# Finer-grained startup and tail of the raw Bass mixture-of-experts kernel: split first loads, shared first-tile work, activation warm-up, per-column final stores

A Trainium2 kernel in raw Bass, reviewed for correctness before it was run.

## The reference

~~~python
import numpy as np
import jax
import jax.numpy as jnp
def _softmax(x, axis=-1):
    return jax.nn.softmax(x, axis=axis)
def _gelu(x):
    return jax.nn.gelu(x, approximate=True)
def _silu(x):
    return jax.nn.silu(x)
def _sigmoid(x):
    return jax.nn.sigmoid(x)
def _layernorm(x, axis=-1, eps=1e-05):
    m = jnp.mean(x, axis=axis, keepdims=True)
    v = jnp.var(x, axis=axis, keepdims=True)
    return (x - m) / jnp.sqrt(v + eps)
def _scatter_add(tgt, idx, src, axis=0):
    return tgt.at[idx].add(src)
def _segment_sum(src, seg, n):
    return jax.ops.segment_sum(src, seg, n)
kernel_name = 'mk_cond_resid_d1_seqx_r4_d7d879'
def setup_inputs(seed: int=0):
    np.random.seed(seed)
    _w = jnp.asarray
    def _rec_inputs():
        import jax
        import jax.numpy as jnp
        _rk = jax.random.key(seed)
        x = -0.0005207 + 1.001 * jax.random.normal(jax.random.fold_in(_rk, 1), (16, 256, 256), jnp.float32)
        _lenS = 256 - jax.random.randint(jax.random.fold_in(_rk, 7), (16,), 0, max(1, 256 // 4) + 1, jnp.int32)
        _lenS2 = 256 - jax.random.randint(jax.random.fold_in(_rk, 8), (16,), 0, max(1, 256 // 4) + 1, jnp.int32)
        fside_Bx8_0 = jax.random.uniform(jax.random.fold_in(_rk, 11), (16, 8), jnp.float32, 0.0, 0.556406)
        condB_sharedgateprob = jax.random.uniform(jax.random.fold_in(_rk, 12), (16,), jnp.float32, 0.0, 0.794948)
        return (x, fside_Bx8_0, condB_sharedgateprob)
    x, fside_Bx8_0, condB_sharedgateprob = _rec_inputs()
    def _L0_cond_setup():
        import jax, jax.numpy as jnp
        import numpy as np
        E, B, S, D, F = (8, 2, 256, 256, 1024)
        key = jax.random.key(seed)
        ks = jax.random.split(key, 9)
        sc_d = 1.0 / np.sqrt(D)
        sc_f = 1.0 / np.sqrt(F)
        hidden_states = jax.random.normal(ks[0], (B, S, D), dtype=jnp.float32)
        gating_probs = jax.nn.softmax(jax.random.normal(ks[1], (B, E), dtype=jnp.float32), axis=-1)
        shared_gate_prob = jax.nn.sigmoid(jax.random.normal(ks[2], (B, 1), dtype=jnp.float32))
        Wg = jax.random.normal(ks[3], (E, D, F), dtype=jnp.float32) * sc_d
        Wu = jax.random.normal(ks[4], (E, D, F), dtype=jnp.float32) * sc_d
        Wd = jax.random.normal(ks[5], (E, F, D), dtype=jnp.float32) * sc_f
        Sg = jax.random.normal(ks[6], (D, F), dtype=jnp.float32) * sc_d
        Su = jax.random.normal(ks[7], (D, F), dtype=jnp.float32) * sc_d
        Sd = jax.random.normal(ks[8], (F, D), dtype=jnp.float32) * sc_f
        return {'hidden_states': hidden_states, 'gating_probs': gating_probs, 'shared_gate_prob': shared_gate_prob, 'Wg': Wg, 'Wu': Wu, 'Wd': Wd, 'Sg': Sg, 'Su': Su, 'Sd': Sd}
    _L0_cond_all = _L0_cond_setup()
    _L0_cond_in = {k: v for k, v in _L0_cond_all.items() if k in ('Wg', 'Wu', 'Wd', 'Sg', 'Su', 'Sd')}
    del _L0_cond_all
    return {'x': x, 'fside_Bx8_0': fside_Bx8_0, 'condB_sharedgateprob': condB_sharedgateprob, 'L0_cond_Wg': _L0_cond_in['Wg'], 'L0_cond_Wu': _L0_cond_in['Wu'], 'L0_cond_Wd': _L0_cond_in['Wd'], 'L0_cond_Sg': _L0_cond_in['Sg'], 'L0_cond_Su': _L0_cond_in['Su'], 'L0_cond_Sd': _L0_cond_in['Sd']}
def reference(x, fside_Bx8_0, condB_sharedgateprob, L0_cond_Wg, L0_cond_Wu, L0_cond_Wd, L0_cond_Sg, L0_cond_Su, L0_cond_Sd):
    import jax
    import jax.numpy as jnp
    def _L0_cond_ref(hidden_states, gating_probs, shared_gate_prob, Wg, Wu, Wd, Sg, Su, Sd):
        import jax, jax.numpy as jnp
        import numpy as np
        E, B, S, D, F = (8, 2, 256, 256, 1024)
        h = hidden_states
        g = jnp.einsum('bsd,edf->ebsf', h, Wg)
        u = jnp.einsum('bsd,edf->ebsf', h, Wu)
        expert_outs = jnp.einsum('ebsf,efd->ebsd', jax.nn.silu(g) * u, Wd)
        expert_output = jnp.einsum('be,ebsd->bsd', gating_probs, expert_outs)
        shared = jnp.einsum('bsf,fd->bsd', jax.nn.silu(h @ Sg) * (h @ Su), Sd)
        sg = shared_gate_prob[:, :, None]
        return (1.0 - sg) * expert_output + sg * shared
    x = x + _L0_cond_ref(x, fside_Bx8_0, condB_sharedgateprob[:, None], L0_cond_Wg, L0_cond_Wu, L0_cond_Wd, L0_cond_Sg, L0_cond_Su, L0_cond_Sd)
    return x
_drawn_inputs = setup_inputs
def setup_inputs(seed=0):
    import zlib
    import numpy as np
    out = dict(_drawn_inputs(seed))
    spreads = {}
    factors = {}
    for name, (base, spread) in spreads.items():
        noise = np.random.default_rng([zlib.crc32(name.encode()), seed]).standard_normal(out[name].shape)
        drawn = base * np.exp(spread * noise) if base else spread * noise
        out[name] = jnp.asarray(drawn.astype(out[name].dtype))
    for name, factor in factors.items():
        out[name] = (out[name] * factor).astype(out[name].dtype)
    return out
~~~

## The kernel before

This version passed the check below.

~~~python
from contextlib import ExitStack
import concourse.bass as bass
from concourse import mybir
F32 = mybir.dt.float32
F32R = mybir.dt.float32r
ALU = mybir.AluOpType
ACT = mybir.ActivationFunctionType
P = 128
TOKENS = 512
S_BUFS = 2
H_BUFS = 4
def moe_kernel(nc, xT, w, probs, shared_gate, out):
    TILES, _, DC, _ = xT.shape
    EXPERTS, CHUNKS, _, W_COLS = w.shape
    BATCH, ROUTED = probs.shape
    D = DC * P
    HALVES = BATCH // TILES
    SEQ = TOKENS // HALVES
    assert EXPERTS == ROUTED + 1 and W_COLS == 3 * D and TILES % 2 == 0 and HALVES * TILES == BATCH
    UNITS = TILES * CHUNKS
    PAIRS = (TILES - 2) // 2
    FREED = 2
    with ExitStack() as ctx:
        def sb(name, shape, dt=F32):
            return ctx.enter_context(nc.sbuf_tensor(name, shape, dt))
        def sem(name):
            return ctx.enter_context(nc.semaphore(name))
        acc = sb("acc", [P, TILES, DC, TOKENS])
        x_hi = sb("x_hi", [P, TILES, DC, TOKENS], F32R)
        x_lo = sb("x_lo", [P, TILES, DC, TOKENS], F32R)
        w_raw = sb("w_raw", [P, CHUNKS, W_COLS])
        w_hi = sb("w_hi", [P, CHUNKS, W_COLS], F32R)
        w_lo = sb("w_lo", [P, CHUNKS, W_COLS], F32R)
        silu = sb("silu", [P, S_BUFS, TOKENS])
        h = sb("h", [P, S_BUFS, TOKENS])
        h_hi = sb("h_hi", [P, H_BUFS, TOKENS], F32R)
        h_lo = sb("h_lo", [P, H_BUFS, TOKENS], F32R)
        probs_sb = sb("probs_sb", [P, BATCH, ROUTED])
        shared_sb = sb("shared_sb", [P, BATCH])
        routed_part = sb("routed_part", [P, BATCH])
        coef = sb("coef", [P, EXPERTS * BATCH])
        gate_ps = ctx.enter_context(nc.psum_tensor("gate_ps", [P, 2, TOKENS], F32))
        up_ps = ctx.enter_context(nc.psum_tensor("up_ps", [P, 2, TOKENS], F32))
        down_ps = ctx.enter_context(nc.psum_tensor("down_ps", [P, 2, DC, TOKENS], F32))
        w_loaded = [sem(f"w_loaded{k}") for k in range(CHUNKS)]
        x_loaded = [sem(f"x_loaded{t}") for t in range(TILES)]
        gates_loaded = sem("gates_loaded")
        stored = sem("stored")
        w_hi_done = sem("w_hi_done")
        w_split = sem("w_split")
        x0_hi_done = sem("x0_hi_done")
        x0_split = sem("x0_split")
        x_hi_done = sem("x_hi_done")
        x_split = sem("x_split")
        gate_done = sem("gate_done")
        up_done = sem("up_done")
        down_done = sem("down_done")
        silu_done = sem("silu_done")
        prod_done = sem("prod_done")
        h_hi_done = sem("h_hi_done")
        h_split = sem("h_split")
        tile_added = sem("tile_added")
        coef_steps = sem("coef_steps")
        block = ctx.enter_context(nc.Block())
        @block.sync
        def _(sp):
            def load_weights(e, k):
                sp.dma_start(w_raw[:, k, :], w[e, k]).then_inc(w_loaded[k], 16)
            def load_tokens(t):
                sp.dma_start(acc[:, t], xT[t]).then_inc(x_loaded[t], 16)
            load_weights(0, 0)
            load_tokens(0)
            for k in range(1, CHUNKS):
                load_weights(0, k)
            for t in range(1, TILES):
                load_tokens(t)
            with sp.Fori(1, EXPERTS) as e:
                for k in range(CHUNKS):
                    sp.wait_ge(w_split, (e - 1) * CHUNKS + k + 1)
                    sp.dma_start(w_raw[:, k, :], w[bass.ds(e, 1), k, :, :].rearrange("a p c -> (a p) c")).then_inc(w_loaded[k], 16)
            with sp.Fori(0, TILES) as t:
                sp.wait_ge(tile_added, (EXPERTS - 1) * TILES + 1 + t)
                sp.dma_start(
                    out[bass.ds(t, 1)].rearrange("a p c n -> (a p) c n"),
                    acc[:, bass.ds(t, 1)].rearrange("p a c n -> p (a c) n"),
                ).then_inc(stored, 16)
            sp.wait_ge(stored, 16 * TILES)
        @block.gpsimd
        def _(pool):
            pool.dma_start(probs_sb[:], probs.partition_broadcast(P)).then_inc(gates_loaded, 16)
            pool.dma_start(shared_sb[:], shared_gate.partition_broadcast(P)).then_inc(gates_loaded, 16)
            for t in range(1, TILES):
                pool.wait_ge(x_loaded[t], 16)
                nc.gpsimd.tensor_copy(x_hi[:, t], acc[:, t]).then_inc(x_hi_done, 1)
                pool.wait_ge(x_hi_done, t)
                nc.gpsimd.tensor_tensor(x_lo[:, t], acc[:, t], x_hi[:, t].bitcast(F32), ALU.subtract).then_inc(x_split, 1)
        @block.tensor
        def _(pe):
            def product(out_ps, hi, lo, pairs):
                n = len(pairs)
                for i, (cols, k, moving_hi, moving_lo) in enumerate(pairs):
                    nc.tensor.matmul(out_ps, hi[:, k, cols], moving_hi, start=(i == 0), stop=False)
                    nc.tensor.matmul(out_ps, hi[:, k, cols], moving_lo, start=False, stop=False)
                    last = nc.tensor.matmul(out_ps, lo[:, k, cols], moving_hi, start=False, stop=(i == n - 1))
                return last
            def tile_x(t):
                if isinstance(t, int):
                    return [(x_hi[:, t, c, :], x_lo[:, t, c, :]) for c in range(DC)]
                return [
                    tuple(x[:, bass.ds(t, 1), c, :].rearrange("p a n -> p (a n)") for x in (x_hi, x_lo))
                    for c in range(DC)
                ]
            def gate_up(T, k, x, wait_banks=True):
                pe.wait_ge(w_split, w_ready(T, k))
                for ps, column0, done, used in ((gate_ps, 0, gate_done, silu_done), (up_ps, D, up_done, prod_done)):
                    if wait_banks:
                        pe.wait_ge(used, T * CHUNKS + k - 1)
                    pairs = [
                        (slice(column0 + c * P, column0 + (c + 1) * P), k, x[c][0], x[c][1]) for c in range(DC)
                    ]
                    product(ps[:, k % 2, :], w_hi, w_lo, pairs).then_inc(done, 1)
            def w_ready(T, k):
                return ready[0] * CHUNKS + k + 1
            ready = [0]
            def down(T, k, parity):
                pe.wait_ge(h_split, T * CHUNKS + k + 1)
                for c in range(DC):
                    cols = slice(2 * D + c * P, 2 * D + (c + 1) * P)
                    o = down_ps[:, parity, c, :]
                    hh, hl = h_hi[:, k % H_BUFS, :], h_lo[:, k % H_BUFS, :]
                    nc.tensor.matmul(o, w_hi[:, k, cols], hh, start=(k == 0), stop=False)
                    nc.tensor.matmul(o, w_hi[:, k, cols], hl, start=False, stop=False)
                    last = nc.tensor.matmul(o, w_lo[:, k, cols], hh, start=False, stop=(k == CHUNKS - 1))
                last.then_inc(down_done, 1)
            def tile(T, parity, x, following, wait_x=None, wait_added=True, next_expert=None):
                for k in range(CHUNKS):
                    down(T, k, parity)
                    if k < CHUNKS - 2:
                        gate_up(T, k + 2, x)
                    elif following is not None:
                        if k == CHUNKS - 2 and wait_x is not None:
                            pe.wait_ge(x_split, wait_x)
                        if k == CHUNKS - 2 and wait_added:
                            pe.wait_ge(tile_added, T)
                        if next_expert is not None:
                            ready[0] = next_expert
                        gate_up(T + 1, k + 2 - CHUNKS, following)
            def pairs_of(e):
                ready[0] = e
                with pe.Fori(0, PAIRS) as q:
                    t = 2 * q + 1
                    T = e * TILES + t
                    xs = [tile_x(t), tile_x(t + 1), tile_x(t + 2)]
                    tile(T, 1, xs[0], xs[1], wait_x=t + 1)
                    tile(T + 1, 0, xs[1], xs[2], wait_x=t + 2)
            last_t = TILES - 1
            pe.wait_ge(x0_split, 1)
            gate_up(0, 0, tile_x(0), wait_banks=False)
            gate_up(0, 1, tile_x(0), wait_banks=False)
            tile(0, 0, tile_x(0), tile_x(1), wait_x=1, wait_added=False)
            with pe.Fori(0, EXPERTS - 1) as e:
                pairs_of(e)
                tile(e * TILES + last_t, 1, tile_x(last_t), tile_x(0), next_expert=e + 1)
                tile((e + 1) * TILES, 0, tile_x(0), tile_x(1))
            pairs_of(EXPERTS - 1)
            tile((EXPERTS - 1) * TILES + last_t, 1, tile_x(last_t), None)
        @block.scalar
        def _(act):
            def split_weights(e, k, down_unit=None):
                act.wait_ge(w_loaded[k], (e + 1) * 16)
                if down_unit is not None:
                    act.wait_ge(down_done, down_unit + 1)
                nc.scalar.copy(w_hi[:, k, :], w_raw[:, k, :]).then_inc(w_hi_done, 1)
            def unit(T, k, first=False):
                n = T * CHUNKS + k
                act.wait_ge(gate_done, n + 1)
                if not (first and k < S_BUFS):
                    act.wait_ge(prod_done, n + 1 - S_BUFS)
                nc.scalar.activation(silu[:, k % S_BUFS, :], gate_ps[:, k % 2, :], ACT.Silu).then_inc(silu_done, 1)
                act.wait_ge(prod_done, n + 1)
                if not (first and k < H_BUFS):
                    act.wait_ge(down_done, n + 1 - H_BUFS)
                nc.scalar.copy(h_hi[:, k % H_BUFS, :], h[:, k % S_BUFS, :]).then_inc(h_hi_done, 1)
            def tile(T, first=False, splits=None):
                for k in range(CHUNKS):
                    unit(T, k, first)
                    if splits is not None:
                        splits(k)
            def late_splits(e, T_last):
                def at(k):
                    c = k + CHUNKS - FREED
                    if c < CHUNKS:
                        split_weights(e, c, None if T_last is None else T_last * CHUNKS + c)
                return at
            def early_splits(e, T_last):
                def at(k):
                    c = k - FREED
                    if c >= 0:
                        split_weights(e, c, T_last * CHUNKS + c)
                return at
            def pairs_of(e):
                with act.Fori(0, PAIRS) as q:
                    T = e * TILES + 2 * q + 1
                    tile(T)
                    tile(T + 1)
            last_t = TILES - 1
            split_weights(0, 0)
            act.wait_ge(x_loaded[0], 16)
            nc.scalar.copy(x_hi[:, 0], acc[:, 0]).then_inc(x0_hi_done, 1)
            for k in range(1, CHUNKS - FREED):
                split_weights(0, k)
            tile(0, first=True, splits=late_splits(0, None))
            with act.Fori(0, EXPERTS - 1) as e:
                pairs_of(e)
                T_last = e * TILES + last_t
                tile(T_last, splits=early_splits(e + 1, T_last))
                tile(T_last + 1, splits=late_splits(e + 1, T_last))
            pairs_of(EXPERTS - 1)
            tile((EXPERTS - 1) * TILES + last_t)
        @block.vector
        def _(dve):
            def split_weights(e, k):
                dve.wait_ge(w_hi_done, e * CHUNKS + k + 1)
                nc.vector.tensor_tensor(w_lo[:, k, :], w_raw[:, k, :], w_hi[:, k, :].bitcast(F32), ALU.subtract).then_inc(w_split, 1)
            def add_tile(T, t, parity, half, last=False):
                if half == 0:
                    dve.wait_ge(down_done, (T + 1) * CHUNKS)
                s = slice(half * SEQ, (half + 1) * SEQ)
                a = acc[:, t, :, s] if isinstance(t, int) else acc[:, bass.ds(t, 1), :, s].rearrange("p a c n -> p (a c) n")
                c = T * HALVES + half
                c = coef[:, c : c + 1] if isinstance(c, int) else coef[:, bass.ds(c, 1)]
                ins = nc.vector.scalar_tensor_tensor(a, down_ps[:, parity, :, s], c, a, ALU.mult, ALU.add)
                if half == HALVES - 1:
                    ins.then_inc(tile_added, 1)
            def unit(T, k, first=False, between=None):
                n = T * CHUNKS + k
                dve.wait_ge(up_done, n + 1)
                dve.wait_ge(silu_done, n + 1)
                if not (first and k < S_BUFS):
                    dve.wait_ge(h_split, n + 1 - S_BUFS)
                nc.vector.tensor_tensor(h[:, k % S_BUFS, :], silu[:, k % S_BUFS, :], up_ps[:, k % 2, :], ALU.mult).then_inc(prod_done, 1)
                if between is not None:
                    between()
                dve.wait_ge(h_hi_done, n + 1)
                nc.vector.tensor_tensor(
                    h_lo[:, k % H_BUFS, :], h[:, k % S_BUFS, :], h_hi[:, k % H_BUFS, :].bitcast(F32), ALU.subtract
                ).then_inc(h_split, 1)
            def tile(T, parity, previous=None, first=False, splits=None):
                for k in range(CHUNKS):
                    between = None
                    if previous is not None and 1 <= k <= HALVES:
                        def between(half=k - 1):
                            add_tile(T - 1, previous, 1 - parity, half)
                    unit(T, k, first, between)
                    if splits is not None:
                        splits(k)
            def late_splits(e):
                return lambda k: split_weights(e, k + CHUNKS - FREED) if k < FREED else None
            def early_splits(e):
                return lambda k: split_weights(e, k - FREED) if k >= FREED else None
            def pairs_of(e):
                with dve.Fori(0, PAIRS) as q:
                    T = e * TILES + 2 * q + 1
                    tile(T, 1, previous=2 * q)
                    tile(T + 1, 0, previous=2 * q + 1)
            last_t = TILES - 1
            split_weights(0, 0)
            dve.wait_ge(x0_hi_done, 1)
            nc.vector.tensor_tensor(x_lo[:, 0], acc[:, 0], x_hi[:, 0].bitcast(F32), ALU.subtract).then_inc(x0_split, 1)
            for k in range(1, CHUNKS - FREED):
                split_weights(0, k)
            dve.wait_ge(gates_loaded, 32)
            nc.vector.tensor_scalar(routed_part[:], shared_sb[:], -1.0, 1.0, ALU.mult, ALU.add).then_inc(coef_steps, 1)
            nc.vector.tensor_copy(coef[:, ROUTED * BATCH :], shared_sb[:]).then_inc(coef_steps, 1)
            dve.wait_ge(coef_steps, 2)
            for e in range(ROUTED):
                nc.vector.tensor_tensor(coef[:, e * BATCH : (e + 1) * BATCH], probs_sb[:, :, e], routed_part[:], ALU.mult).then_inc(coef_steps, 1)
            dve.wait_ge(coef_steps, 2 + ROUTED)
            tile(0, 0, first=True, splits=late_splits(0))
            dve.wait_ge(x_split, TILES - 1)
            with dve.Fori(0, EXPERTS - 1) as e:
                pairs_of(e)
                T_last = e * TILES + last_t
                tile(T_last, 1, previous=last_t - 1, splits=early_splits(e + 1))
                tile(T_last + 1, 0, previous=last_t, splits=late_splits(e + 1))
            pairs_of(EXPERTS - 1)
            T_last = (EXPERTS - 1) * TILES + last_t
            tile(T_last, 1, previous=last_t - 1)
            for half in range(HALVES):
                add_tile(T_last, last_t, 1, half)
def kernel(x, fside_Bx8_0, condB_sharedgateprob, L0_cond_Wg, L0_cond_Wu, L0_cond_Wd, L0_cond_Sg, L0_cond_Su, L0_cond_Sd):
    import numpy as np
    import concourse.bacc as bacc
    from concourse.bass_utils import run_bass_kernel_spmd
    batch, seq, d = x.shape
    routed, _, f = L0_cond_Wg.shape
    tiles, dc, chunks = batch * seq // TOKENS, d // P, f // P
    xT = np.ascontiguousarray(np.asarray(x).reshape(tiles, TOKENS, dc, P).transpose(0, 3, 2, 1))
    def up(a):
        return a.reshape(-1, dc, P, chunks, P).transpose(0, 3, 2, 1, 4).reshape(-1, chunks, P, d)
    def down(a):
        return a.reshape(-1, chunks, P, d)
    w = np.concatenate(
        [
            np.concatenate([up(np.asarray(g)), up(np.asarray(u)), down(np.asarray(dn))], axis=3)
            for g, u, dn in ((L0_cond_Wg, L0_cond_Wu, L0_cond_Wd), (L0_cond_Sg, L0_cond_Su, L0_cond_Sd))
        ]
    )
    arrays = {
        "xT": xT,
        "w": np.ascontiguousarray(w),
        "probs": np.ascontiguousarray(fside_Bx8_0),
        "shared_gate": np.ascontiguousarray(condB_sharedgateprob),
    }
    nc = bacc.Bacc("TRN2", target_bir_lowering=False, num_devices=1)
    args = [nc.dram_tensor(n, a.shape, mybir.dt.from_np(a.dtype), kind="ExternalInput").ap() for n, a in arrays.items()]
    out = nc.dram_tensor("outT", xT.shape, F32, kind="ExternalOutput").ap()
    moe_kernel(nc, *args, out)
    r = run_bass_kernel_spmd(nc, [arrays], core_ids=[0])
    got = r.results[0]["outT"]
    return np.ascontiguousarray(got.transpose(0, 3, 2, 1)).reshape(batch, seq, d)
~~~

## The change

The change shortens the head and tail of the pipeline. The first weight chunk and first token tile arrive as smaller DMAs, VectorE and ScalarE share the hi/lo splitting, and TensorE starts the first gate product as soon as each piece is ready. A dummy Silu is issued while the first loads are in flight, and the coefficient arithmetic moves behind tile 0. At the end, the last up/gate product is issued earlier, and each 128-row column of the last tile is added and stored as soon as its sum completes.

~~~diff
--- before.py
+++ after.py
@@ -19,8 +19,11 @@
     assert EXPERTS == ROUTED + 1 and W_COLS == 3 * D and TILES % 2 == 0 and HALVES * TILES == BATCH
     UNITS = TILES * CHUNKS
     PAIRS = (TILES - 2) // 2
     FREED = 2
+    LEAD = 3
+    GATE = slice(0, D)
+    REST = slice(D, 3 * D)
     with ExitStack() as ctx:
         def sb(name, shape, dt=F32):
             return ctx.enter_context(nc.sbuf_tensor(name, shape, dt))
         def sem(name):
@@ -38,17 +41,22 @@
         probs_sb = sb("probs_sb", [P, BATCH, ROUTED])
         shared_sb = sb("shared_sb", [P, BATCH])
         routed_part = sb("routed_part", [P, BATCH])
         coef = sb("coef", [P, EXPERTS * BATCH])
+        warm = sb("warm", [P, 1])
         gate_ps = ctx.enter_context(nc.psum_tensor("gate_ps", [P, 2, TOKENS], F32))
         up_ps = ctx.enter_context(nc.psum_tensor("up_ps", [P, 2, TOKENS], F32))
         down_ps = ctx.enter_context(nc.psum_tensor("down_ps", [P, 2, DC, TOKENS], F32))
+        w0_gate_loaded = sem("w0_gate_loaded")
+        x0_loaded = [sem(f"x0_loaded{c}") for c in range(DC)]
         w_loaded = [sem(f"w_loaded{k}") for k in range(CHUNKS)]
-        x_loaded = [sem(f"x_loaded{t}") for t in range(TILES)]
+        x_loaded = [sem(f"x_loaded{t}") for t in range(1, TILES)]
         gates_loaded = sem("gates_loaded")
         stored = sem("stored")
         w_hi_done = sem("w_hi_done")
         w_split = sem("w_split")
+        w0_gate_hi_done = sem("w0_gate_hi_done")
+        w0_gate_split = sem("w0_gate_split")
         x0_hi_done = sem("x0_hi_done")
         x0_split = sem("x0_split")
         x_hi_done = sem("x_hi_done")
         x_split = sem("x_split")
@@ -59,39 +67,49 @@
         prod_done = sem("prod_done")
         h_hi_done = sem("h_hi_done")
         h_split = sem("h_split")
         tile_added = sem("tile_added")
+        last_sums = sem("last_sums")
+        last_added = sem("last_added")
         coef_steps = sem("coef_steps")
+        warm_set = sem("warm_set")
+        warmed = sem("warmed")
         block = ctx.enter_context(nc.Block())
         @block.sync
         def _(sp):
             def load_weights(e, k):
                 sp.dma_start(w_raw[:, k, :], w[e, k]).then_inc(w_loaded[k], 16)
             def load_tokens(t):
-                sp.dma_start(acc[:, t], xT[t]).then_inc(x_loaded[t], 16)
-            load_weights(0, 0)
-            load_tokens(0)
+                sp.dma_start(acc[:, t], xT[t]).then_inc(x_loaded[t - 1], 16)
+            sp.dma_start(acc[:, 0, 0, :], xT[0, :, 0, :]).then_inc(x0_loaded[0], 16)
+            sp.dma_start(w_raw[:, 0, GATE], w[0, 0, :, GATE]).then_inc(w0_gate_loaded, 16)
+            for c in range(1, DC):
+                sp.dma_start(acc[:, 0, c, :], xT[0, :, c, :]).then_inc(x0_loaded[c], 16)
+            sp.dma_start(w_raw[:, 0, REST], w[0, 0, :, REST]).then_inc(w_loaded[0], 16)
             for k in range(1, CHUNKS):
                 load_weights(0, k)
             for t in range(1, TILES):
                 load_tokens(t)
             with sp.Fori(1, EXPERTS) as e:
                 for k in range(CHUNKS):
                     sp.wait_ge(w_split, (e - 1) * CHUNKS + k + 1)
                     sp.dma_start(w_raw[:, k, :], w[bass.ds(e, 1), k, :, :].rearrange("a p c -> (a p) c")).then_inc(w_loaded[k], 16)
-            with sp.Fori(0, TILES) as t:
+            with sp.Fori(0, TILES - 1) as t:
                 sp.wait_ge(tile_added, (EXPERTS - 1) * TILES + 1 + t)
                 sp.dma_start(
                     out[bass.ds(t, 1)].rearrange("a p c n -> (a p) c n"),
                     acc[:, bass.ds(t, 1)].rearrange("p a c n -> p (a c) n"),
                 ).then_inc(stored, 16)
-            sp.wait_ge(stored, 16 * TILES)
+            for c in range(DC):
+                sp.wait_ge(last_added, c + 1)
+                sp.dma_start(out[TILES - 1, :, c, :], acc[:, TILES - 1, c, :]).then_inc(stored, 16)
+            sp.wait_ge(stored, 16 * (TILES - 1 + DC))
         @block.gpsimd
         def _(pool):
             pool.dma_start(probs_sb[:], probs.partition_broadcast(P)).then_inc(gates_loaded, 16)
             pool.dma_start(shared_sb[:], shared_gate.partition_broadcast(P)).then_inc(gates_loaded, 16)
             for t in range(1, TILES):
-                pool.wait_ge(x_loaded[t], 16)
+                pool.wait_ge(x_loaded[t - 1], 16)
                 nc.gpsimd.tensor_copy(x_hi[:, t], acc[:, t]).then_inc(x_hi_done, 1)
                 pool.wait_ge(x_hi_done, t)
                 nc.gpsimd.tensor_tensor(x_lo[:, t], acc[:, t], x_hi[:, t].bitcast(F32), ALU.subtract).then_inc(x_split, 1)
         @block.tensor
@@ -109,62 +127,81 @@
                 return [
                     tuple(x[:, bass.ds(t, 1), c, :].rearrange("p a n -> p (a n)") for x in (x_hi, x_lo))
                     for c in range(DC)
                 ]
-            def gate_up(T, k, x, wait_banks=True):
-                pe.wait_ge(w_split, w_ready(T, k))
-                for ps, column0, done, used in ((gate_ps, 0, gate_done, silu_done), (up_ps, D, up_done, prod_done)):
+            def first_gate():
+                g = gate_ps[:, 0, :]
+                for c in range(DC):
+                    cols = slice(c * P, (c + 1) * P)
+                    if c == 0:
+                        pe.wait_ge(w0_gate_hi_done, 1)
+                    pe.wait_ge(x0_hi_done, c + 1)
+                    nc.tensor.matmul(g, w_hi[:, 0, cols], x_hi[:, 0, c, :], start=(c == 0), stop=False)
+                    pe.wait_ge(x0_split, c + 1)
+                    nc.tensor.matmul(g, w_hi[:, 0, cols], x_lo[:, 0, c, :], start=False, stop=False)
+                pe.wait_ge(w0_gate_split, 1)
+                for c in range(DC):
+                    cols = slice(c * P, (c + 1) * P)
+                    last = nc.tensor.matmul(g, w_lo[:, 0, cols], x_hi[:, 0, c, :], start=False, stop=(c == DC - 1))
+                last.then_inc(gate_done, 1)
+            def gate_up(e, T, k, x, wait_banks=True, only_up=False):
+                pe.wait_ge(w_split, e * CHUNKS + k + 1)
+                sides = ((gate_ps, 0, gate_done, silu_done), (up_ps, D, up_done, prod_done))
+                for ps, column0, done, used in sides[1:] if only_up else sides:
                     if wait_banks:
                         pe.wait_ge(used, T * CHUNKS + k - 1)
                     pairs = [
                         (slice(column0 + c * P, column0 + (c + 1) * P), k, x[c][0], x[c][1]) for c in range(DC)
                     ]
                     product(ps[:, k % 2, :], w_hi, w_lo, pairs).then_inc(done, 1)
-            def w_ready(T, k):
-                return ready[0] * CHUNKS + k + 1
-            ready = [0]
-            def down(T, k, parity):
+            def down(T, k, parity, very_last=False):
                 pe.wait_ge(h_split, T * CHUNKS + k + 1)
                 for c in range(DC):
                     cols = slice(2 * D + c * P, 2 * D + (c + 1) * P)
                     o = down_ps[:, parity, c, :]
                     hh, hl = h_hi[:, k % H_BUFS, :], h_lo[:, k % H_BUFS, :]
                     nc.tensor.matmul(o, w_hi[:, k, cols], hh, start=(k == 0), stop=False)
                     nc.tensor.matmul(o, w_hi[:, k, cols], hl, start=False, stop=False)
                     last = nc.tensor.matmul(o, w_lo[:, k, cols], hh, start=False, stop=(k == CHUNKS - 1))
+                    if very_last and c < DC - 1:
+                        last.then_inc(last_sums, 1)
                 last.then_inc(down_done, 1)
-            def tile(T, parity, x, following, wait_x=None, wait_added=True, next_expert=None):
+            def tile(e, T, parity, x, following, wait_x=None, wait_added=True, next_expert=None):
                 for k in range(CHUNKS):
                     down(T, k, parity)
                     if k < CHUNKS - 2:
-                        gate_up(T, k + 2, x)
-                    elif following is not None:
-                        if k == CHUNKS - 2 and wait_x is not None:
-                            pe.wait_ge(x_split, wait_x)
-                        if k == CHUNKS - 2 and wait_added:
-                            pe.wait_ge(tile_added, T)
-                        if next_expert is not None:
-                            ready[0] = next_expert
-                        gate_up(T + 1, k + 2 - CHUNKS, following)
+                        gate_up(e, T, k + 2, x)
+                        continue
+                    if k == CHUNKS - 2 and wait_x is not None:
+                        pe.wait_ge(x_split, wait_x)
+                    if k == CHUNKS - 2 and wait_added:
+                        pe.wait_ge(tile_added, T)
+                    gate_up(e if next_expert is None else next_expert, T + 1, k + 2 - CHUNKS, following)
+            def last_tile(e, T, parity, x):
+                for k in range(CHUNKS):
+                    if k == CHUNKS - 3:
+                        gate_up(e, T, CHUNKS - 1, x)
+                    down(T, k, parity, very_last=(k == CHUNKS - 1))
+                    if k < CHUNKS - 3:
+                        gate_up(e, T, k + 2, x)
             def pairs_of(e):
-                ready[0] = e
                 with pe.Fori(0, PAIRS) as q:
                     t = 2 * q + 1
                     T = e * TILES + t
                     xs = [tile_x(t), tile_x(t + 1), tile_x(t + 2)]
-                    tile(T, 1, xs[0], xs[1], wait_x=t + 1)
-                    tile(T + 1, 0, xs[1], xs[2], wait_x=t + 2)
+                    tile(e, T, 1, xs[0], xs[1], wait_x=t + 1)
+                    tile(e, T + 1, 0, xs[1], xs[2], wait_x=t + 2)
             last_t = TILES - 1
-            pe.wait_ge(x0_split, 1)
-            gate_up(0, 0, tile_x(0), wait_banks=False)
-            gate_up(0, 1, tile_x(0), wait_banks=False)
-            tile(0, 0, tile_x(0), tile_x(1), wait_x=1, wait_added=False)
+            first_gate()
+            gate_up(0, 0, 0, tile_x(0), wait_banks=False, only_up=True)
+            gate_up(0, 0, 1, tile_x(0), wait_banks=False)
+            tile(0, 0, 0, tile_x(0), tile_x(1), wait_x=1, wait_added=False)
             with pe.Fori(0, EXPERTS - 1) as e:
                 pairs_of(e)
-                tile(e * TILES + last_t, 1, tile_x(last_t), tile_x(0), next_expert=e + 1)
-                tile((e + 1) * TILES, 0, tile_x(0), tile_x(1))
+                tile(e, e * TILES + last_t, 1, tile_x(last_t), tile_x(0), next_expert=e + 1)
+                tile(e + 1, (e + 1) * TILES, 0, tile_x(0), tile_x(1))
             pairs_of(EXPERTS - 1)
-            tile((EXPERTS - 1) * TILES + last_t, 1, tile_x(last_t), None)
+            last_tile(EXPERTS - 1, (EXPERTS - 1) * TILES + last_t, 1, tile_x(last_t))
         @block.scalar
         def _(act):
             def split_weights(e, k, down_unit=None):
                 act.wait_ge(w_loaded[k], (e + 1) * 16)
@@ -185,13 +222,16 @@
                 for k in range(CHUNKS):
                     unit(T, k, first)
                     if splits is not None:
                         splits(k)
+            def first_splits(k):
+                if k + LEAD < CHUNKS:
+                    split_weights(0, k + LEAD)
             def late_splits(e, T_last):
                 def at(k):
                     c = k + CHUNKS - FREED
                     if c < CHUNKS:
-                        split_weights(e, c, None if T_last is None else T_last * CHUNKS + c)
+                        split_weights(e, c, T_last * CHUNKS + c)
                 return at
             def early_splits(e, T_last):
                 def at(k):
                     c = k - FREED
@@ -203,14 +243,20 @@
                     T = e * TILES + 2 * q + 1
                     tile(T)
                     tile(T + 1)
             last_t = TILES - 1
-            split_weights(0, 0)
-            act.wait_ge(x_loaded[0], 16)
-            nc.scalar.copy(x_hi[:, 0], acc[:, 0]).then_inc(x0_hi_done, 1)
-            for k in range(1, CHUNKS - FREED):
+            act.wait_ge(warm_set, 1)
+            nc.scalar.activation(warm[:], warm[:], ACT.Silu).then_inc(warmed, 1)
+            act.wait_ge(w0_gate_loaded, 16)
+            nc.scalar.copy(w_hi[:, 0, GATE], w_raw[:, 0, GATE]).then_inc(w0_gate_hi_done, 1)
+            for c in range(1, DC):
+                act.wait_ge(x0_loaded[c], 16)
+                nc.scalar.copy(x_hi[:, 0, c, :], acc[:, 0, c, :]).then_inc(x0_hi_done, 1)
+            act.wait_ge(w_loaded[0], 16)
+            nc.scalar.copy(w_hi[:, 0, REST], w_raw[:, 0, REST]).then_inc(w_hi_done, 1)
+            for k in range(1, LEAD):
                 split_weights(0, k)
-            tile(0, first=True, splits=late_splits(0, None))
+            tile(0, first=True, splits=first_splits)
             with act.Fori(0, EXPERTS - 1) as e:
                 pairs_of(e)
                 T_last = e * TILES + last_t
                 tile(T_last, splits=early_splits(e + 1, T_last))
@@ -221,9 +267,9 @@
         def _(dve):
             def split_weights(e, k):
                 dve.wait_ge(w_hi_done, e * CHUNKS + k + 1)
                 nc.vector.tensor_tensor(w_lo[:, k, :], w_raw[:, k, :], w_hi[:, k, :].bitcast(F32), ALU.subtract).then_inc(w_split, 1)
-            def add_tile(T, t, parity, half, last=False):
+            def add_tile(T, t, parity, half):
                 if half == 0:
                     dve.wait_ge(down_done, (T + 1) * CHUNKS)
                 s = slice(half * SEQ, (half + 1) * SEQ)
                 a = acc[:, t, :, s] if isinstance(t, int) else acc[:, bass.ds(t, 1), :, s].rearrange("p a c n -> p (a c) n")
@@ -253,8 +299,11 @@
                             add_tile(T - 1, previous, 1 - parity, half)
                     unit(T, k, first, between)
                     if splits is not None:
                         splits(k)
+            def first_splits(k):
+                if k + LEAD < CHUNKS:
+                    split_weights(0, k + LEAD)
             def late_splits(e):
                 return lambda k: split_weights(e, k + CHUNKS - FREED) if k < FREED else None
             def early_splits(e):
                 return lambda k: split_weights(e, k - FREED) if k >= FREED else None
@@ -262,33 +311,57 @@
                 with dve.Fori(0, PAIRS) as q:
                     T = e * TILES + 2 * q + 1
                     tile(T, 1, previous=2 * q)
                     tile(T + 1, 0, previous=2 * q + 1)
+            def coefficients():
+                dve.wait_ge(gates_loaded, 32)
+                nc.vector.tensor_scalar(routed_part[:], shared_sb[:], -1.0, 1.0, ALU.mult, ALU.add).then_inc(coef_steps, 1)
+                nc.vector.tensor_copy(coef[:, ROUTED * BATCH :], shared_sb[:]).then_inc(coef_steps, 1)
+                dve.wait_ge(coef_steps, 2)
+                for e in range(ROUTED):
+                    nc.vector.tensor_tensor(coef[:, e * BATCH : (e + 1) * BATCH], probs_sb[:, :, e], routed_part[:], ALU.mult).then_inc(coef_steps, 1)
+                dve.wait_ge(coef_steps, 2 + ROUTED)
             last_t = TILES - 1
-            split_weights(0, 0)
-            dve.wait_ge(x0_hi_done, 1)
-            nc.vector.tensor_tensor(x_lo[:, 0], acc[:, 0], x_hi[:, 0].bitcast(F32), ALU.subtract).then_inc(x0_split, 1)
-            for k in range(1, CHUNKS - FREED):
+            nc.vector.memset(warm[:], 0.0).then_inc(warm_set, 1)
+            dve.wait_ge(x0_loaded[0], 16)
+            nc.vector.tensor_copy(x_hi[:, 0, 0, :], acc[:, 0, 0, :]).then_inc(x0_hi_done, 1)
+            for c in range(DC):
+                dve.wait_ge(x0_hi_done, c + 1)
+                nc.vector.tensor_tensor(
+                    x_lo[:, 0, c, :], acc[:, 0, c, :], x_hi[:, 0, c, :].bitcast(F32), ALU.subtract
+                ).then_inc(x0_split, 1)
+            dve.wait_ge(w0_gate_hi_done, 1)
+            nc.vector.tensor_tensor(
+                w_lo[:, 0, GATE], w_raw[:, 0, GATE], w_hi[:, 0, GATE].bitcast(F32), ALU.subtract
+            ).then_inc(w0_gate_split, 1)
+            dve.wait_ge(w_hi_done, 1)
+            nc.vector.tensor_tensor(
+                w_lo[:, 0, REST], w_raw[:, 0, REST], w_hi[:, 0, REST].bitcast(F32), ALU.subtract
+            ).then_inc(w_split, 1)
+            for k in range(1, LEAD):
                 split_weights(0, k)
-            dve.wait_ge(gates_loaded, 32)
-            nc.vector.tensor_scalar(routed_part[:], shared_sb[:], -1.0, 1.0, ALU.mult, ALU.add).then_inc(coef_steps, 1)
-            nc.vector.tensor_copy(coef[:, ROUTED * BATCH :], shared_sb[:]).then_inc(coef_steps, 1)
-            dve.wait_ge(coef_steps, 2)
-            for e in range(ROUTED):
-                nc.vector.tensor_tensor(coef[:, e * BATCH : (e + 1) * BATCH], probs_sb[:, :, e], routed_part[:], ALU.mult).then_inc(coef_steps, 1)
-            dve.wait_ge(coef_steps, 2 + ROUTED)
-            tile(0, 0, first=True, splits=late_splits(0))
-            dve.wait_ge(x_split, TILES - 1)
+            tile(0, 0, first=True, splits=first_splits)
+            coefficients()
             with dve.Fori(0, EXPERTS - 1) as e:
                 pairs_of(e)
                 T_last = e * TILES + last_t
                 tile(T_last, 1, previous=last_t - 1, splits=early_splits(e + 1))
                 tile(T_last + 1, 0, previous=last_t, splits=late_splits(e + 1))
             pairs_of(EXPERTS - 1)
             T_last = (EXPERTS - 1) * TILES + last_t
             tile(T_last, 1, previous=last_t - 1)
-            for half in range(HALVES):
-                add_tile(T_last, last_t, 1, half)
+            for c in range(DC):
+                if c < DC - 1:
+                    dve.wait_ge(last_sums, c + 1)
+                else:
+                    dve.wait_ge(down_done, (T_last + 1) * CHUNKS)
+                for half in range(HALVES):
+                    s = slice(half * SEQ, (half + 1) * SEQ)
+                    a, at = acc[:, last_t, c, s], T_last * HALVES + half
+                    ins = nc.vector.scalar_tensor_tensor(
+                        a, down_ps[:, 1, c, s], coef[:, at : at + 1], a, ALU.mult, ALU.add
+                    )
+                ins.then_inc(last_added, 1)
 def kernel(x, fside_Bx8_0, condB_sharedgateprob, L0_cond_Wg, L0_cond_Wu, L0_cond_Wd, L0_cond_Sg, L0_cond_Su, L0_cond_Sd):
     import numpy as np
     import concourse.bacc as bacc
     from concourse.bass_utils import run_bass_kernel_spmd
~~~

## The check

The check is the build for the chip, then a run in the instruction-level simulator with its race detector on. The run must end, and the outputs must be finite and agree with the reference within bounds. The ways it can end:

A. it passes
B. a data race: two accesses to the same memory (SBUF, PSUM or DRAM) that nothing orders, a PSUM bank conflict among them
C. a semaphore race: a wait that different increments can meet, or an increment or clear that is not ordered with a wait and can change what the wait sees
D. deadlock or hang: instructions wait on each other for ever, whether the build finds the cycle, the simulator stops, or the run times out
E. NaN or inf turns up in an output or on the way
F. wrong values: finite, but they differ from the reference by more than the check allows
G. a read of memory that was never written or still holds another tile's data, or an access out of bounds
H. the build refuses the kernel: no space, an operand or instruction that the hardware rules do not allow, or a check of the builder such as low-precision accumulation
I. the chip stops the program with an error

## The review, before the run

Numbers: TILES=8, CHUNKS=8, DC=2, HALVES=2, EXPERTS=9, PAIRS=3, LEAD=3, last T=71.

**First tile, `x0_hi_done` (least trusted).** This semaphore now has two producers.
- VectorE increments it after `nc.vector.tensor_copy(x_hi[:, 0, 0, :], acc[:, 0, 0, :])`.
- ScalarE increments it after `nc.scalar.copy(x_hi[:, 0, c, :], ...)` for c=1.

The VectorE copy waits only for `x0_loaded[0]`. The ScalarE copy waits for `warm_set`, `w0_gate_loaded` and `x0_loaded[1]`. `warm_set` is incremented by the memset before VectorE's copy, so it does not order the two increments. The loads cannot order them either: they do not depend on VectorE.

Two waits use the intermediate value 1. `pe.wait_ge(x0_hi_done, c + 1)` at c=0 guards the matmul reading `x_hi[:, 0, 0, :]`. `dve.wait_ge(x0_hi_done, c + 1)` at c=0 guards VectorE's own read-after-write. ScalarE's c=1 increment alone can satisfy either, and then says nothing about column 0. The likely timing hides this: column 0 is loaded first, and ScalarE does the warm-up and the gate copy before column 1. Still, no line makes VectorE's increment the first. The wait for 2 is sound, since it needs both. In the old code ScalarE alone incremented this semaphore.

**Other first-chunk semaphores.** `w0_gate_hi_done` has only ScalarE; `w0_gate_split` and `x0_split` have only VectorE. The REST half goes through `w_hi_done` 1, then `w_split` 1. The expert-1 reload of `w_raw[:, 0]` waits for `w_split` 1, after both halves are read. Safe.

**Counts.** `w_split` gets 1 (REST), then k=1,2, then k+3 for k=0..4, which makes 8, all from VectorE; `w_hi_done` gets the same 8 from ScalarE. `gate_up(3)` needs 4, supplied after unit 0. No cycle.

**Removed `dve.wait_ge(x_split, TILES - 1)`.** VectorE writes `acc[:, t]` only after `down_done`. TensorE passed `x_split >= t` before that tile's products: `wait_x` is 1, then 2 through 7 over the three pairs. GpSimd's reads therefore stay ordered before the write.

**Coefficients.** They now follow tile 0, but the first `add_tile(0, ...)` is inside T=1. `coef_steps` still reaches 10 first.

**`last_tile`.** `gate_up(7)` precedes `down(5)`. It needs `silu_done` and `prod_done` of 71·8+6, meaning units through 5. Those depend on `gate_up(5)` and on older `down` calls, all already issued. Every chunk gets one gate/up and one down.

**`down_ps` parity 1 at T=71.** Tile 70 waits `tile_added >= 70`, so T=69's sums have been consumed.

**Tail.** `last_sums` is 1 after column 0; column 1 uses `down_done` 576. VectorE reads bank [1,0] while TensorE writes [1,1], which are different banks. The SP loop needs `tile_added` up to 71, supplied by `add_tile(70, ...)`. Per-column stores wait for `last_added` 1 and 2. `stored` totals 16·9=144, matching its wait.

**Expert indices.** The explicit `e` gives the same thresholds as `ready[0]` did, including `next_expert=e + 1` and the following `tile(e + 1, ...)`.

**Shapes and space.** SBUF holds about 195 KiB per partition, and `warm` adds four bytes. The eight PSUM banks are unchanged. The last coefficient columns are 142 and 143 of 144. DMA and operand shapes match.

**Uninitialised reads and numerics.** `warm` is set to zero and guarded by `warm_set`. The accumulation terms are the same, with only the first gate's order changed. The hi/lo split is unchanged.

The build and arithmetic look sound. What remains is whether the detector objects to two unordered producers behind a wait for 1; the previous version has no partial wait of this kind.

Chances: A 15%, B 9%, C 70%, D 2%, E 0.5%, F 1%, G 1%, H 1%, I 0.5%.

Forecast: C.

## The result

The version failed with a semaphore race.

~~~text
SemaphoreRace: Activation (I-1958) increments semaphore 124:x0_hi_done from 1 to 2 and is not ordered after DVE (I-2574)'s wait for it >= 1, which can be met by DVE (I-2572) (incremented it to 1) and also by this update: on hardware the wait may pass after either.
~~~

## The repair

A later version passed the same check. Against the failing version:

~~~diff
--- before.py
+++ after.py
@@ -56,7 +56,7 @@
         w_split = sem("w_split")
         w0_gate_hi_done = sem("w0_gate_hi_done")
         w0_gate_split = sem("w0_gate_split")
-        x0_hi_done = sem("x0_hi_done")
+        x0_hi_done = [sem(f"x0_hi_done{c}") for c in range(DC)]
         x0_split = sem("x0_split")
         x_hi_done = sem("x_hi_done")
         x_split = sem("x_split")
@@ -134,7 +134,7 @@
                     cols = slice(c * P, (c + 1) * P)
                     if c == 0:
                         pe.wait_ge(w0_gate_hi_done, 1)
-                    pe.wait_ge(x0_hi_done, c + 1)
+                    pe.wait_ge(x0_hi_done[c], 1)
                     nc.tensor.matmul(g, w_hi[:, 0, cols], x_hi[:, 0, c, :], start=(c == 0), stop=False)
                     pe.wait_ge(x0_split, c + 1)
                     nc.tensor.matmul(g, w_hi[:, 0, cols], x_lo[:, 0, c, :], start=False, stop=False)
@@ -250,7 +250,7 @@
             nc.scalar.copy(w_hi[:, 0, GATE], w_raw[:, 0, GATE]).then_inc(w0_gate_hi_done, 1)
             for c in range(1, DC):
                 act.wait_ge(x0_loaded[c], 16)
-                nc.scalar.copy(x_hi[:, 0, c, :], acc[:, 0, c, :]).then_inc(x0_hi_done, 1)
+                nc.scalar.copy(x_hi[:, 0, c, :], acc[:, 0, c, :]).then_inc(x0_hi_done[c], 1)
             act.wait_ge(w_loaded[0], 16)
             nc.scalar.copy(w_hi[:, 0, REST], w_raw[:, 0, REST]).then_inc(w_hi_done, 1)
             for k in range(1, LEAD):
@@ -323,9 +323,9 @@
             last_t = TILES - 1
             nc.vector.memset(warm[:], 0.0).then_inc(warm_set, 1)
             dve.wait_ge(x0_loaded[0], 16)
-            nc.vector.tensor_copy(x_hi[:, 0, 0, :], acc[:, 0, 0, :]).then_inc(x0_hi_done, 1)
+            nc.vector.tensor_copy(x_hi[:, 0, 0, :], acc[:, 0, 0, :]).then_inc(x0_hi_done[0], 1)
             for c in range(DC):
-                dve.wait_ge(x0_hi_done, c + 1)
+                dve.wait_ge(x0_hi_done[c], 1)
                 nc.vector.tensor_tensor(
                     x_lo[:, 0, c, :], acc[:, 0, c, :], x_hi[:, 0, c, :].bitcast(F32), ALU.subtract
                 ).then_inc(x0_split, 1)
~~~

## Why

The change splits the first tile's rounding between two engines but leaves both on one counter. VectorE rounds column 0 with `nc.vector.tensor_copy(x_hi[:, 0, 0, :], acc[:, 0, 0, :]).then_inc(x0_hi_done, 1)`. ScalarE rounds column 1 with `nc.scalar.copy(x_hi[:, 0, c, :], acc[:, 0, c, :]).then_inc(x0_hi_done, 1)`; DC is 2, so c is 1 only.

VectorE then waits with `dve.wait_ge(x0_hi_done, c + 1)` before it subtracts. At c=0 that is a wait for 1. The wait is meant to say that column 0 is finished, but a count of 1 only says that some producer has finished.

In the run, VectorE (I-2572) took the semaphore from 0 to 1 and ScalarE (I-1958) took it from 1 to 2. The tool asks whether the second increment is ordered after the wait for 1 (I-2574). It is not.

Before its column 1 copy, ScalarE waits for `warm_set`, `w0_gate_loaded` and `x0_loaded[1]`. Only `warm_set` comes from VectorE, and the memset that raises it stands before VectorE's copy. The other two come from DMAs that do not depend on VectorE.

So another legal order exists. ScalarE's copy completes first, the semaphore reads 1, and VectorE's wait passes while its own copy of column 0 is unfinished. `x_lo[:, 0, 0, :]` would then be computed from an unfinished `x_hi`.

TensorE's `pe.wait_ge(x0_hi_done, c + 1)` at c=0 has the same weakness and guards the first matmul's read of `x_hi[:, 0, 0, :]`. The message names only VectorE's wait. Whether TensorE's wait would have been reported by itself is not run.

The wait for 2 at c=1 is sound on both engines, because only both increments together reach 2.

The repair makes `x0_hi_done` a list with one semaphore per column. VectorE increments `x0_hi_done[0]`, ScalarE increments `x0_hi_done[c]`, and both readers wait for `x0_hi_done[c]` to reach 1. Each semaphore now has one increment in the whole kernel, so a wait for 1 can be met only by the copy it guards.

That cures the fault rather than silencing the check: the early pass is no longer possible. All five changed lines are needed, namely the declaration, the two increments and the two waits. Nothing unrelated is in the repair.

`x0_split` keeps its cumulative `c + 1` waits. All its increments come from VectorE, and the repaired version passed with it.

The evidence does not show how close the two increments came in time. The message proves a missing order, not that wrong values appeared.

## On a chip

It could do real harm: if ScalarE's increment landed first, VectorE and TensorE could read column 0 of `x_hi` before it was complete and produce wrong sums without an error. The Trainium skill's page "VectorE: DVE Perf Modes" reports stale same-engine reads on trn2, in the access patterns it measured (none of them exactly this one), when no semaphore separates two consecutive operations, and a wait passed early gives no such separation. That the order can invert follows from the code; how often it would on a chip is not run.

## The review in hindsight

The review forecast C and put the fault in the place it trusted least. The deciding step was to list the producers of `x0_hi_done` and ask what lies between them: "`warm_set` is incremented by the memset before VectorE's copy, so it does not order the two increments." It then separated the wait for 1, which either producer can meet, from the wait for 2, which needs both.

It also expected the normal timing to put VectorE first. The tool's "from 1 to 2" for ScalarE confirms that order for the run, and the checker objected all the same.

The review named both exposed waits, TensorE's and VectorE's; the message prints one. No real flaw shows in this argument.

## What to carry to other kernels

When work that one engine did is shared between two, look again at every semaphore that work increments. A cumulative wait of c + 1 that is below the full total names the c-th piece only while something in the code forces the increments to come in the order of the pieces. With two unordered producers, a wait below the full total can be met by the wrong one; give each piece its own semaphore, as the passing version did. A favourable order in the simulated run is no defence, since the checker asks whether any line enforces it.
